# A change to a kernel

A Trainium2 kernel in Tile for eight cores. Each change is traced through the code before it is run; then its result is given, and at the end why.

## The inputs

From the reference program:

~~~python
kernel_name = 'mk_prb_d1_jaxref_r2_cb913a'
_drawn_inputs = setup_float32
def setup_float32(seed: int=0):
    np.random.seed(seed)
    _w = jnp.asarray
    def _L0_attn_setup():
        import jax, jax.numpy as jnp
        import numpy as np
        D_EMB = 512
        D_ATTN = 512
        NUM_HEADS = 16
        HEAD_DIM = D_ATTN // NUM_HEADS
        SEQ = 1024
        BS = 2
        key = jax.random.key(0)
        ks = jax.random.split(key, 6)
        s = 1.0 / np.sqrt(D_EMB)
        return {'x': jax.random.normal(ks[0], (BS, SEQ, D_EMB), dtype=jnp.float32), 'W_q': jax.random.uniform(ks[1], (D_ATTN, D_EMB), jnp.float32, -s, s), 'W_k': jax.random.uniform(ks[2], (D_ATTN, D_EMB), jnp.float32, -s, s), 'W_v': jax.random.uniform(ks[3], (D_ATTN, D_EMB), jnp.float32, -s, s), 'W_o': jax.random.uniform(ks[4], (D_ATTN, D_ATTN), jnp.float32, -s, s), 'b_o': jax.random.uniform(ks[5], (D_ATTN,), jnp.float32, -s, s)}
    _L0_attn_in = _L0_attn_setup()
    def _L0_ffn_setup():
        import jax, jax.numpy as jnp
        import numpy as np
        DIM = 512
        def _reference_tuple_inner(x, W_r, W_k, W_v, mu_r, mu_k):
            B, T, C = x.shape
            x_prev = jnp.concatenate([jnp.zeros((B, 1, C), x.dtype), x[:, :-1, :]], axis=1)
            xr = mu_r * x + (1.0 - mu_r) * x_prev
            xk = mu_k * x + (1.0 - mu_k) * x_prev
            r = jax.nn.sigmoid(jnp.einsum('btc,dc->btd', xr, W_r))
            k = jnp.einsum('btc,dc->btd', xk, W_k)
            k_act = jnp.square(jax.nn.relu(k))
            out = r * jnp.einsum('btc,dc->btd', k_act, W_v)
            new_state = x[:, -1, :]
            return (out, new_state)
        key = jax.random.key(0)
        ks = jax.random.split(key, 6)
        B, T, C = (8, 1024, DIM)
        x = jax.random.normal(ks[0], (B, T, C), dtype=jnp.float32)
        s = 1.0 / np.sqrt(C)
        W_r = jax.random.uniform(ks[1], (C, C), jnp.float32, -s, s)
        W_k = jax.random.uniform(ks[2], (C, C), jnp.float32, -s, s)
        W_v = jax.random.uniform(ks[3], (C, C), jnp.float32, -s, s)
        mu_r = jax.random.uniform(ks[4], (C,), jnp.float32)
        mu_k = jax.random.uniform(ks[5], (C,), jnp.float32)
        return {'x': x, 'W_r': W_r, 'W_k': W_k, 'W_v': W_v, 'mu_r': mu_r, 'mu_k': mu_k}
    _L0_ffn_in = _L0_ffn_setup()
    _d = {'L0_attn_x': _L0_attn_in['x'], 'L0_attn_W_q': _L0_attn_in['W_q'], 'L0_attn_W_k': _L0_attn_in['W_k'], 'L0_attn_W_v': _L0_attn_in['W_v'], 'L0_attn_W_o': _L0_attn_in['W_o'], 'L0_attn_b_o': _L0_attn_in['b_o'], 'L0_ffn_W_r': _L0_ffn_in['W_r'], 'L0_ffn_W_k': _L0_ffn_in['W_k'], 'L0_ffn_W_v': _L0_ffn_in['W_v'], 'L0_ffn_mu_r': _L0_ffn_in['mu_r'], 'L0_ffn_mu_k': _L0_ffn_in['mu_k']}
    _x0 = _d['L0_attn_x']
    _d['L0_attn_x'] = jax.random.normal(jax.random.fold_in(jax.random.key(0), 1), (4, 2048, 512), dtype=_x0.dtype)
    del _x0
    return _d
def setup_float32(seed=0):
    import zlib
    import numpy as np
    out = dict(_drawn_inputs(seed))
    spreads = {}
    factors = {'L0_attn_W_q': 6.755, 'L0_attn_W_k': 6.449, 'L0_ffn_W_r': 3.158, 'L0_ffn_mu_r': 6.455}
    for name, (base, spread) in spreads.items():
        noise = np.random.default_rng([zlib.crc32(name.encode()), seed]).standard_normal(out[name].shape)
        drawn = base * np.exp(spread * noise) if base else spread * noise
        out[name] = jnp.asarray(drawn.astype(out[name].dtype))
    for name, factor in factors.items():
        out[name] = (out[name] * factor).astype(out[name].dtype)
    return out
def setup_inputs():
    return {k: jnp.asarray(v).astype(jnp.bfloat16) for k, v in setup_float32(0).items()}
~~~

## The kernel

This version passes the check below. Parts that the changes do not touch are left out, as marked.

~~~python
import types
import numpy as np
import ml_dtypes
import concourse.bass as bass
from concourse import mybir
from concourse.libnrt import PhysicalAddress, get_dma_mask_from_physical, logical_to_physical_core_id
from concourse.kernels.custom_comms.operand import DstId, remote_transfer
BF = mybir.dt.bfloat16
F32 = mybir.dt.float32
I32 = mybir.dt.int32
OP = mybir.AluOpType
ACTF = mybir.ActivationFunctionType
# ... lines 13 to 18 left out
def exact_path(tc, ins, outs, ident_d):
    nc = tc.nc
    xf = ins["L0_attn_x"][:, :, :].rearrange("b t c -> (b t) c")
    of = outs[0][:, :, :].rearrange("b t c -> (b t) c")
    names = {"Q": "L0_attn_W_q", "K": "L0_attn_W_k", "V": "L0_attn_W_v", "O": "L0_attn_W_o", "r": "L0_ffn_W_r", "k": "L0_ffn_W_k", "v": "L0_ffn_W_v"}
    with tc.sbuf_pool(name="fb", bufs=1) as fb, tc.sbuf_pool(name="fw", bufs=2) as fw, tc.psum_pool(name="fs", bufs=1) as fs, tc.psum_pool(name="fm", bufs=2) as fm, tc.psum_pool(name="fc", bufs=2) as fc:
        ident = fb.tile([128, 128], BF, name="f_id")
        nc.sync.dma_start(out=ident[:], in_=ident_d[:, :])
        WT = {}
        for n in names:
            w = fw.tile([128, 4, 512], BF, name="f_w", tag="f_w")
            nc.sync.dma_start(out=w[:], in_=ins[names[n]][:, :].rearrange("(n p) c -> p n c", p=128))
            WT[n] = fb.tile([128, 4, 512], BF, name="f_wt" + n)
            for k in range(4):
                m = fm.tile([128, 512], BF, name="f_m", tag="f_m")
                for a in range(4):
                    nc.tensor.transpose(m[:, a * 128:(a + 1) * 128], w[:, a, k * 128:(k + 1) * 128], ident[:])
                nc.vector.tensor_copy(WT[n][:, k, :], m[:])
        mask = fb.tile([128, 4096], BF, name="f_mask")
        nc.gpsimd.memset(mask[:], 0.0)
        nc.gpsimd.affine_select(mask[:], mask[:], [[-1, 4096]], OP.is_ge, -1e9, base=2048, channel_multiplier=1)
        bo = fb.tile([128, 512], BF, name="f_bo")
        nc.sync.dma_start(out=bo[:], in_=ins["L0_attn_b_o"][:].unsqueeze(0).to_broadcast([128, 512]))
        mu = fb.tile([128, 2, 4], BF, name="f_mu")
        for i, n in enumerate(["L0_ffn_mu_r", "L0_ffn_mu_k"]):
            nc.sync.dma_start(out=mu[:, i, :], in_=ins[n][:].rearrange("(n p) -> p n", p=128))
        om = fb.tile([128, 2, 4], F32, name="f_om")
        nc.vector.tensor_scalar(om[:], mu[:], -1.0, 1.0, OP.mult, OP.add)
        xnT = fb.tile([128, 4, 2049], BF, name="f_xnT")
        nc.gpsimd.memset(xnT[:, :, 0:1], 0.0)
        QK = [fb.tile([128, 4, 2048], BF, name=f"f_qk{i}") for i in range(2)]
        V = fb.tile([128, 16, 512], BF, name="f_V")
        with tc.For_i(0, 4, 1) as b:
            for t in range(16):
                x = fw.tile([128, 512], BF, name="f_x", tag="f_x")
                nc.sync.dma_start(out=x[:], in_=xf[bass.ds(b * 2048 + t * 128, 128), :])
# ... lines 55 to 70 left out
                m = fm.tile([128, 4, 128], BF, name="f_m", tag="f_m")
                for k in range(4):
                    nc.tensor.transpose(m[:, k, :], xn[:, k * 128:(k + 1) * 128], ident[:])
                nc.vector.tensor_copy(xnT[:, :, 1 + t * 128:129 + t * 128], m[:])
            for i, n in enumerate("QK"):
                for g in range(4):
                    for c in range(4):
                        m = fm.tile([128, 512], F32, name="f_m", tag="f_m")
                        for k in range(4):
                            nc.tensor.matmul(m[:], lhsT=WT[n][:, k, g * 128:(g + 1) * 128], rhs=xnT[:, k, 1 + c * 512:513 + c * 512], start=k == 0, stop=k == 3)
                        nc.vector.tensor_copy(QK[i][:, g, c * 512:(c + 1) * 512], m[:])
            for t in range(16):
                m = fm.tile([128, 512], F32, name="f_m", tag="f_m")
                for k in range(4):
                    nc.tensor.matmul(m[:], lhsT=xnT[:, k, 1 + t * 128:129 + t * 128], rhs=WT["V"][:, k, :], start=k == 0, stop=k == 3)
                nc.vector.tensor_copy(V[:, t, :], m[:])
            with tc.For_i(0, 16, 1) as qt:
                x = fw.tile([128, 512], BF, name="f_x", tag="f_x")
                nc.sync.dma_start(out=x[:], in_=xf[bass.ds(b * 2048 + qt * 128, 128), :])
                qs = fb.tile([128, 4, 128], BF, name="f_qs")
                nc.vector.tensor_copy(qs[:], QK[0][:, :, bass.ds(qt * 128, 128)])
                xs = fb.tile([128, 4, 129], BF, name="f_xs")
                nc.vector.tensor_copy(xs[:], xnT[:, :, bass.ds(qt * 128, 129)])
                mk = fb.tile([128, 2048], BF, name="f_mk")
                nc.vector.tensor_copy(mk[:], mask[:, bass.ds(2048 - qt * 128, 2048)])
                ctx = fb.tile([128, 512], BF, name="f_ctx")
                for h in range(16):
# ... lines 98 to 101 left out
                    sm = fb.tile([128, 2048], F32, name="f_sm", tag="f_sm")
# ... lines 103 to 106 left out
                    P = fb.tile([128, 2048], BF, name="f_P", tag="f_P")
# ... lines 108 to 110 left out
                    PT = fb.tile([128, 16, 128], BF, name="f_PT", tag="f_PT")
                    for j in range(4):
                        m = fm.tile([128, 4, 128], BF, name="f_m", tag="f_m")
                        for i in range(4):
                            nc.tensor.transpose(m[:, i, :], P[:, (4 * j + i) * 128:(4 * j + i + 1) * 128], ident[:])
                        nc.vector.tensor_copy(PT[:, 4 * j:4 * j + 4, :], m[:])
                    cc = fc.tile([128, 32], F32, name="f_c", tag="f_c")
                    for t in range(16):
                        nc.tensor.matmul(cc[:], lhsT=PT[:, t, :], rhs=V[:, t, h * 32:(h + 1) * 32], start=t == 0, stop=t == 15)
                    nc.vector.tensor_scalar(ctx[:, h * 32:(h + 1) * 32], cc[:], l[:, 0:1], None, OP.mult)
                d = fb.tile([128, 4, 128], BF, name="f_d")
                nc.vector.tensor_tensor(d[:], xs[:, :, 0:128], xs[:, :, 1:129], OP.subtract)
                xx = [fb.tile([128, 4, 128], BF, name=f"f_xx{i}") for i in range(2)]
                for i in range(2):
                    for k in range(4):
                        nc.vector.scalar_tensor_tensor(xx[i][:, k, :], d[:, k, :], om[:, i, k:k + 1], xs[:, k, 1:129], OP.mult, OP.add)
                m = fm.tile([128, 512], F32, name="f_m", tag="f_m")
                for k in range(4):
                    nc.tensor.matmul(m[:], lhsT=xx[0][:, k, :], rhs=WT["r"][:, k, :], start=k == 0, stop=k == 3)
                th = fb.tile([128, 512], F32, name="f_th")
                nc.scalar.activation(th[:], m[:], ACTF.Tanh, scale=0.5)
                ka = fb.tile([128, 4, 128], BF, name="f_ka")
                kr = fb.tile([128, 128], BF, name="f_kr")
                for a in range(4):
                    m = fm.tile([128, 128], F32, name="f_m", tag="f_m")
                    for k in range(4):
                        nc.tensor.matmul(m[:], lhsT=WT["k"][:, k, a * 128:(a + 1) * 128], rhs=xx[1][:, k, :], start=k == 0, stop=k == 3)
                    nc.vector.tensor_scalar(kr[:], m[:], float(np.sqrt(0.5)), 0.0, OP.mult, OP.max)
                    nc.vector.tensor_tensor(ka[:, a, :], kr[:], kr[:], OP.mult)
                m = fm.tile([128, 512], F32, name="f_m", tag="f_m")
                for k in range(4):
                    nc.tensor.matmul(m[:], lhsT=ka[:, k, :], rhs=WT["v"][:, k, :], start=k == 0, stop=k == 3)
# ... lines 143 to 145 left out
                m = fm.tile([128, 4, 128], BF, name="f_m", tag="f_m")
                for k in range(4):
                    nc.tensor.transpose(m[:, k, :], ctx[:, k * 128:(k + 1) * 128], ident[:])
                ct = fb.tile([128, 4, 128], BF, name="f_ct")
                nc.vector.tensor_copy(ct[:], m[:])
                m = fm.tile([128, 512], F32, name="f_m", tag="f_m")
                for k in range(4):
                    nc.tensor.matmul(m[:], lhsT=ct[:, k, :], rhs=WT["O"][:, k, :], start=k == 0, stop=k == 3)
                o = fw.tile([128, 512], BF, name="f_o", tag="f_o")
                nc.vector.tensor_tensor(o[:], th[:], m[:], OP.add)
                nc.sync.dma_start(out=of[bass.ds(b * 2048 + qt * 128, 128), :], in_=o[:])
def kernel(tc, ins, outs):
    nc = tc.nc
    x, out = ins["L0_attn_x"], outs[0]
    xf = x[:, :, :].rearrange("b t c -> (b t) c")
    of = out[:, :, :].rearrange("b t c -> (b t) c")
    pid = nc.sync.partition_id()
    b0 = (pid // 2) * 2048
    half = pid % 2
# ... lines 165 to 173 left out
    tm = np.where(np.arange(128)[:, None] > np.arange(128)[None, :], -1e9, 0.0).astype(ml_dtypes.bfloat16)
    hm = np.zeros((128, 2, 2, 128), ml_dtypes.bfloat16)
    for r in range(128):
        for z in range(2):
            hm[r, 0, z, z * 64 + r % 64] = 1.0
            hm[r, 1, z, :] = tm[z * 64 + r % 64]
    hm_d = nc.inline_tensor(hm, name="hm_d")
    blocks = [(512, 512), (1024, 512), (0, 512), (1536, 256), (1792, 256)]
    import contextlib
    keep = contextlib.ExitStack()
    okp = keep.enter_context(tc.sbuf_pool(name="okp", bufs=1))
    ok = okp.tile([128, 1], I32, name="ok")
    with contextlib.ExitStack() as st:
        sb = st.enter_context(tc.sbuf_pool(name="sb", bufs=1))
        wk = st.enter_context(tc.sbuf_pool(name="wk", bufs=2))
        pp = st.enter_context(tc.sbuf_pool(name="pp", bufs=6))
        wn = st.enter_context(tc.sbuf_pool(name="wn", bufs=3))
        ps_s = st.enter_context(tc.psum_pool(name="ps_s", bufs=2))
        ps_a = st.enter_context(tc.psum_pool(name="ps_a", bufs=1))
        ps_m = st.enter_context(tc.psum_pool(name="ps_m", bufs=2))
        def T(shape, dt, name):
            return sb.tile(shape, dt, name=name)
        ET = mybir.EngineType
        ident = T([128, 128], BF, "ident")
        kmask = T([128, 2], F32, "kmask")
        hmask = T([128, 2, 2, 128], BF, "hmask")
        cmask = T([128, 512], F32, "cmask")
        xnT = T([128, 4, 2052], BF, "xnT")
        QT = T([128, 2, 2048], BF, "QT")
# ... lines 203 to 209 stand in the diff
        xb = T([128, 8, 512], BF, "xb")
        lall = T([128, 5, 4, 4, 2], F32, "lall")
        crow = T([128, 4, 512], BF, "crow")
        ones = T([128, 128], BF, "ones")
        zer = T([128, 512], BF, "zer")
        one = T([128, 1], BF, "one")
        fine = T([128, 5, 4, 4, 2], F32, "fine")
        okm = T([128, 1], BF, "okm")
        okn = T([128, 1], BF, "okn")
        LO, HI = slice(0, 64), slice(64, 128)
        ROW = [LO, HI]
        xin = {c: wk.tile([128, 4, 512], BF, name=f"xin{c}", tag="xin") for c in (1, 0, 2, 3)}
        wnat = {}
        def wload(n, name, eng, own=None):
            if own is not None:
                w = wn.tile([128, 2, 512], BF, name="wn" + n, tag="wn")
                src = ins[name][bass.ds(own * 256, 256), :]
            else:
                w = wn.tile([128, 4, 512], BF, name="wn" + n, tag="wn")
                src = ins[name][:, :]
            eng.dma_start(out=w[:], in_=src.rearrange("(n p) c -> p n c", p=128))
            wnat[n] = w
        apid = nc.scalar.partition_id()
        ahalf = apid % 2
        xr4 = lambda c: xf[bass.ds(b0 + c * 512, 512), :].rearrange("(n p) c -> p n c", p=128)
# ... lines 235 to 238 left out
        nc.scalar.dma_start(out=ident[:], in_=ident_d[:, :])
        wload("Q", "L0_attn_W_q", nc.scalar, ahalf)
        wload("K", "L0_attn_W_k", nc.scalar, ahalf)
        nc.sync.dma_start(out=xin[0][:], in_=xr4(0))
        wload("V", "L0_attn_W_v", nc.sync, half)
        nc.gpsimd.dma_start(out=kmask[:], in_=km_d[:, :])
        nc.gpsimd.memset(V[:, :, :, 32:33], 1.0)
        nc.gpsimd.memset(xnT[:, :, 0:2], 0.0)
# ... lines 247 to 252 left out
        def load_late():
            for c in (2, 3):
                nc.sync.dma_start(out=xin[c][:], in_=xr4(c))
            for i, name in enumerate(["L0_ffn_mu_r", "L0_ffn_mu_k"]):
                nc.sync.dma_start(out=mur[:, i, :], in_=ins[name][:].rearrange("(n p) -> p n", p=128))
            nc.sync.dma_start(out=bo[:], in_=ins["L0_attn_b_o"][:].unsqueeze(0).to_broadcast([128, 512]))
            for t, (q0, n) in zip(xoff, blocks):
                nc.sync.dma_start(out=xb[:, t:t + n // 256, :], in_=xf[bass.ds(b0 + half * (n // 2) + q0, n // 2), :].rearrange("(n p) c -> p n c", p=128))
        post = []
        def misc(shape, dt=F32):
            return ps_m.tile(shape, dt, name="misc", tag="misc")
        def evac(o, i, eng=None):
            if eng == "act":
                nc.scalar.copy(out=o, in_=i)
            elif eng == "post":
                post.append(lambda: nc.scalar.copy(out=o, in_=i))
            else:
                nc.vector.tensor_copy(o, i)
        def mm(z, o, lhsT, rhs, start, stop):
            nc.tensor.matmul(o, lhsT=lhsT, rhs=rhs, start=start, stop=stop, skip_group_check=True, tile_position=(64 * z, 0))
        def big(o, lhsT, rhs, start, stop):
            nc.tensor.matmul(o, lhsT=lhsT, rhs=rhs, start=start, stop=stop, skip_group_check=True)
        def wt_units(n, eng=None):
            cols = wcols(n)
            step = 1024 // cols
            def u(k0):
                m = misc([128, step, cols], BF)
                for kk in range(step):
                    for a in range(cols // 128):
# ... lines 282 to 287 stand in the diff
            xn = wk.tile([128, 4, 512], BF, name="xn", tag="xn")
            def stats(t):
                s6 = wk.tile([128, 6], F32, name="s6", tag="s6")
                nc.vector.bn_stats(s6[:], xin[c][:, t, :])
                nc.vector.bn_aggr(mv[:, t, :], s6[:])
            def rstd():
                v = wk.tile([128, 4], F32, name="v", tag="rv")
                y = wk.tile([128, 4], F32, name="y", tag="ry")
                a = wk.tile([128, 4], F32, name="a", tag="ra")
                nc.vector.tensor_scalar(v[:], mv[:, :, 1], 1e-5, None, OP.add)
                yi, vi = y[:].bitcast(I32), v[:].bitcast(I32)
                nc.vector.tensor_scalar(yi, vi, 1, None, OP.logical_shift_right)
                nc.vector.tensor_scalar(yi, yi, -1, 0x5F3759DF, OP.mult, OP.add)
                for it in range(2):
                    nc.vector.tensor_tensor(a[:], y[:], y[:], OP.mult)
                    nc.vector.scalar_tensor_tensor(a[:], a[:], -0.5, v[:], OP.mult, OP.mult)
                    o = rs if it == 1 else y
# ... lines 305 to 318 stand in the diff
                for k in range(4):
                    big(m[:], WT[n][:, k, g * 128:(g + 1) * 128], xnT[:, k, p0:p0 + 512], k == 0, k == 3)
                sl = slice(c * 512, c * 512 + 512)
                if n == "Q":
                    evac(QT[:, g, sl], m[:], eng)
                else:
                    kt = wk.tile([128, 512], BF, name="kt", tag="kt")
                    evac(kt[:], m[:], "act" if eng == "act" else None)
                    for v in range(2):
                        nc.vector.tensor_scalar(KV2[v][:, g, sl], kt[:], kmask[:, v:v + 1], None, OP.mult)
            def vproj(t2, eng=eng):
                m = misc([128, 2, 8, 32])
                for tt in range(2):
                    p0 = 2 + c * 512 + (2 * t2 + tt) * 128
                    for k in range(4):
                        big(m[:, tt].rearrange("p h d -> p (h d)"), xnT[:, k, p0:p0 + 128], WT["V"][:, k, :], tt == 0 and k == 0, k == 3)
                evac(V[:, 4 * c + 2 * t2:4 * c + 2 * t2 + 2, :, 0:32], m[:], eng)
            return types.SimpleNamespace(stats=stats, rstd=rstd, norm=norm, tr=tr, proj=proj, v=vproj)
        def max_units():
            us = []
            cn = wn.tile([128, 4, 4, 128], BF, name="cn", tag="wn")
            cm = wk.tile([128, 4, 4, 2], F32, name="cm", tag="cm", bufs=1)
            us.append(lambda: nc.gpsimd.memset(cn[:], 0.0))
            for p in range(4):
                g, v = p // 2, p % 2
                for qts in ((0, 2), (1,), (3,)):
                    def u(p=p, g=g, v=v, qts=qts):
                        b = [misc([128, 512]) for _ in range(2)]
                        o = 0
                        for qt in qts:
                            nk = (qt + 1) * 128
                            for z in range(2):
                                mm(z, b[z][:, o:o + nk], QT[ROW[z], g, qt * 128:qt * 128 + 128], KV2[v][ROW[z], g, 0:nk], o == 0, True)
                            o += nk
                        for z in range(2):
                            o = 0
                            for qt in qts:
                                nk = (qt + 1) * 128
                                j = wk.tile([128, 512], BF, name="j", tag="junk", bufs=1)
                                nc.vector.tensor_tensor_reduce(j[:, 0:nk], b[z][:, o:o + nk], cmask[:, 512 - nk:512], 1.0, -3e38, OP.add, OP.max, accum_out=cm[:, p, qt, z:z + 1])
                                o += nk
                    us.append(u)
            def u2(p0):
                for p in (p0, p0 + 1):
                    nc.vector.tensor_scalar(cn[:, p, :, 0:65:64], cm[:, p, :, :], -1.0, None, OP.mult)
                m = misc([128, 2, 4, 128], BF)
                for p in range(2):
                    for qt in range(4):
                        nc.tensor.transpose(m[:, p, qt, :], cn[:, p0 + p, qt, :], ident[:])
                evac(crow[:, p0:p0 + 2, :], m[:].rearrange("q p t r -> q p (t r)"))
# ... lines 369 to 372 left out
        def ffn_units(bi):
            q0, n = blocks[bi]
            no = n // 2
            nt = no // 128
            xo = wk.tile([128, 4, 260], BF, name="xo", tag="xo")
            d = wk.tile([128, 4, 256], BF, name="d", tag="d", bufs=1)
            xx = [wk.tile([128, 4, 256], BF, name=f"xx{i}", tag=f"xx{i}") for i in range(2)]
            ka = wk.tile([128, 4, 256], BF, name="ka", tag="ka")
            th = wk.tile([128, 2, 512], F32, name="th", tag="th", bufs=1)
            Ft = wk.tile([128, 2, 512], BF, name="Ft", tag="Ft", bufs=4)
            F_t[bi] = Ft
            def load():
                nc.sync.dma_start(out=xo[:, :, 0:no + 1], in_=xnT[:, :, bass.ds(half * no + (q0 + 1), no + 1)])
            def diff(k):
                nc.gpsimd.tensor_tensor(d[:, k, 0:no], xo[:, k, 0:no], xo[:, k, 1:no + 1], OP.subtract)
            def mix(i, k):
                nc.vector.tensor_scalar(xx[i][:, k, 0:no], d[:, k, 0:no], omu[:, i, k:k + 1], None, OP.mult)
                nc.gpsimd.tensor_tensor(xx[i][:, k, 0:no], xx[i][:, k, 0:no], xo[:, k, 1:no + 1], OP.add)
            def bias(t, h):
                sl = slice(256 * h, 256 * h + 256)
                nc.gpsimd.tensor_tensor(xb[:, xoff[bi] + t, sl], xb[:, xoff[bi] + t, sl], bo[:, sl], OP.add)
# ... lines 394 to 400 stand in the diff
                m = misc([128, na, no])
# ... lines 402 to 415 stand in the diff
            return types.SimpleNamespace(load=load, diff=diff, mix=mix, bias=bias, r=rproj, k=kproj, v=vproj, nt=nt, nk=4 * no // 512)
        def consts():
            nc.vector.tensor_scalar(omu[:], mur[:], -1.0, 1.0, OP.mult, OP.add)
        CT = [wk.tile([128, 2, 2, n // 2], BF, name=f"ct{i}", tag="ct") for i, (q0, n) in enumerate(blocks)]
        CX = [T([128, 2, 2, n // 2], BF, f"cx{i}") for i, (q0, n) in enumerate(blocks)]
        wide = lambda i: 514 if i == 4 else 512
# ... lines 422 to 429 stand in the diff
                    me = arm.logical % 8
                    ts = []
                    for h in range(2):
                        pd = (ps & ~1) | h
                        sel = bits(get_dma_mask_from_physical(ps, pd))
                        sel = sel[:8] if h == 0 else sel[-8:]
                        ts.append(remote_transfer(dst_ids=[DstId(rid=arm.pa.rid, pnc=PhysicalAddress.from_phys(pd).pnc)], dma_engine_mask=sum(1 << e for e in sel), remote_sem=sx[bi].sem, src=CT[bi][:, h], dst=CX[bi][:, me % 2]))
                    cc.remote_dma_fused(ts)
                cc.wait_inc(sx[bi], 16, acquire=[CX[bi][:]], expected_ns=1500)
            def gather(bi):
                q0, n = blocks[bi]
                for arm in tc.SwitchCoreId([mybir.EngineType.Pool, mybir.EngineType.SP], n=512):
# ... lines 442 to 445 left out
                    cc.remote_dma(OG[bi][:, me, :, :], OO[bi][:], remote_sem=sg[bi], pid=PhysicalAddress.from_phys(pd).pnc, routing_id=arm.pa.rid, dma_engine_mask=sum(1 << e for e in sel))
                    if me == 0:
                        cc.wait_inc(sg[bi], 64, acquire=[OG[bi][:, :, :, :]])
                        ov = of.rearrange("(b r) c -> b r c", b=4)[:, q0:q0 + n, :].rearrange("b (h t p) c -> p b h t c", h=2, p=128)
                        for b in range(4):
                            nc.sync.dma_start(out=ov[:, b], in_=OG[bi][:, 2 * b:2 * b + 2, :, 0:512])
            ctxs = {}
            def ctr(bi):
                q0, n = blocks[bi]
                nq, no = n // 128, n // 2
                ctx = ctxs[bi]
                m = misc([128, 2, 2, no], BF)
                for e in range(nq):
                    for g in range(2):
                        hf, off = divmod(e * 128, no)
                        nc.tensor.transpose(m[:, hf, g, off:off + 128], ctx[:, e, g * 128:(g + 1) * 128], ident[:])
                evac(CT[bi][:], m[:])
                exch(bi)
# ... lines 464 to 470 stand in the diff
            end = {}
            units = []
            LAT = 130.0
            def add(name, fn, deps=(), pe=1052.0, mode=128, chain=(), nb=1, pre=0.0):
                units.append(types.SimpleNamespace(name=name, fn=fn, deps=list(deps), pe=pe, mode=mode, chain=list(chain), nb=nb, pre=pre))
            def ready(u):
                return max([0.0] + [end[d] + l for d, l in u.deps]) if all(d in end for d, l in u.deps) else 1e18
            def issue(u):
                t0 = ck["pe"]
                u.fn()
                units.remove(u)
                t = ready(u)
# ... lines 483 to 491 left out
                for e, d in u.chain:
# ... lines 493 to 496 left out
                end[u.name] = t + LAT
                return ck["pe"] - t0
            def pick(only=None):
                for u in [u for u in units if not u.pe]:
                    e = u.chain[0][0] if u.chain else None
# ... lines 502 to 514 left out
            def force(names):
                any(n not in end for n in names) and print('DBGF', round(ck['pe']/1000,1), [n for n in names if n not in end])
                only = set(names)
                for u in reversed(units):
                    if u.name in only:
                        only.update(d for d, l in u.deps)
                while any(n not in end for n in names):
                    u = pick(only)
                    if u:
                        issue(u)
                    else:
                        ck["pe"] += 100.0
                    flush()
# ... lines 528 to 530 left out
            def make_steps(bi):
                q0, n = blocks[bi]
                nkt = (q0 + n) // 128
                order = list(range(q0 // 128, nkt)) + list(range(q0 // 128))
# ... lines 535 to 537 left out
            S, acc, Pt, tS, tP = {}, {}, {}, {}, {}
            sfree, accf = [0.0, 0.0], [0.0]
            def geo(st):
                q0, n = blocks[st[0]]
                tiles = []
                for j, kt in enumerate(st[2]):
# ... lines 544 to 548 left out
            def sstep(st):
# ... lines 550 to 553 left out
                m = ps_s.tile([128, 2, 512], F32, name="S", tag="S")
                S[st] = m
                t = max(ck["pe"], sfree.pop(0))
                for a, (i, lo, cb, dia) in enumerate(tiles):
# ... lines 558 to 572 left out
            def expstep(st):
# ... lines 574 to 578 left out
                nc.scalar.activation(P[:, :, lo0:hi0], S.pop(st)[:, :, lo0:hi0], ACTF.Exp, bias=(0.0 if exact else -SHIFT), scale=SCALE)
# ... lines 580 to 593 left out
            def pvstep(st):
# ... lines 595 to 605 left out
                for a, (i, lo, cb, dia) in enumerate(tiles):
# ... lines 607 to 611 left out
                if last:
                    t1 = wk.tile([128, 4, 2, 33], F32, name="t1", tag="t1")
                    t2 = wk.tile([128, 4, 2, 33], F32, name="t2", tag="t2")
                    rl = wk.tile([128, 4, 2], F32, name="rl", tag="rl")
                    nc.vector.tensor_copy(t1[:, 0:nq], acc[p][1][:, 0:nq])
                    nc.vector.tensor_tensor(t2[:, 0:nq], acc[p][0][:, 0:nq], t1[:, 0:nq], OP.add)
                    nc.vector.tensor_scalar(lall[:, bi, p, 0:nq, :], t2[:, 0:nq, :, 32], 1e-37, None, OP.max)
                    nc.vector.reciprocal(rl[:, 0:nq], lall[:, bi, p, 0:nq, :])
                    for hh in range(2):
                        h = 4 * g + v + 2 * hh
                        nc.vector.tensor_tensor(ctx[:, 0:nq, h * 32:h * 32 + 32], t2[:, 0:nq, hh, 0:32], rl[:, 0:nq, hh:hh + 1].to_broadcast([128, nq, 32]), OP.mult)
# ... lines 623 to 625 left out
                    if p == 3:
                        end[f"ctx{bi}"] = ck["dve"] + LAT
                ck["pe"] = t
            def spin(n):
                b = misc([128, 512])
                for _ in range(n):
                    big(b[:, 0:256], zer[:, 0:128], zer[:, 0:256], True, True)
            with tc.manual_schedule(engines={ET.PE, ET.Activation, ET.DVE}):
                spin(18)
                p1 = prep_units(1, "act")
                p0 = prep_units(0, 'post')
                for t in range(4):
                    p1.stats(t)
                for n in "QK":
                    for u in wt_units(n, "act"):
                        u()
                p1.rstd()
                spin(5)
                for t2 in range(2):
# ... lines 645 to 651 stand in the diff
                p0.rstd()
                p1.proj("K", 0)
                for t in range(4):
                    p0.norm(t)
                for u in wt_units("V", "act"):
# ... lines 657 to 662 stand in the diff
                def add_ln(c, pu, dep=()):
                    for t in range(4):
                        add(f"s{c}{t}", lambda t=t: pu.stats(t), dep, pe=0.0, chain=[("dve", 750.0)])
                    add(f"rs{c}", pu.rstd, [(f"s{c}{t}", 0) for t in range(4)], pe=0.0, chain=[("dve", 1700.0)])
                    for t in range(4):
                        add(f"n{c}{t}", lambda t=t: pu.norm(t), [(f"rs{c}", 0)], pe=0.0, chain=[("dve", 323.0)])
                def add_tr(c, pu):
                    for t2 in range(2):
                        add(f"tr{c}{t2}", lambda t2=t2: pu.tr(t2), [(f"n{c}{2 * t2}", 0), (f"n{c}{2 * t2 + 1}", 0)], pe=856.0, chain=[("dve", 670.0)])
                def add_p(c, pu, what):
# ... lines 673 to 682 stand in the diff
                    q0 = blocks[bi][0]
                    c = q0 // 512
                    old = [(f"fr{prevf[0]}0", 0), (f"fk{prevf[0]}0", 0)] if prevf[0] is not None else []
                    prevf[0] = bi
                    add(f"fl{bi}", f.load, [(f"tr{c}1", 2000)] + ([(f"tr{c - 1}1", 2000)] if c and q0 % 512 == 0 else []) + old + dep, pe=0.0)
                    for k in range(4):
                        add(f"fd{bi}{k}", lambda k=k: f.diff(k), [(f"fl{bi}", 3000)], pe=0.0, chain=[("pool", 623.0)])
                    for i in range(2):
                        for k in range(4):
                            add(f"f{'mn'[i]}{bi}{k}", lambda i=i, k=k: f.mix(i, k), [(f"fd{bi}{k}", 0), ("consts", 0)], pe=0.0, chain=[("dve", 196.0), ("pool", 623.0)])
                    for t in range(f.nt):
                        for h in range(2):
                            add(f"fb{bi}{t}{h}", lambda t=t, h=h: f.bias(t, h), [(f"fn{bi}{k}", 0) for k in range(4)], pe=0.0, chain=[("pool", 623.0)])
# ... lines 696 to 716 stand in the diff
                add_ln(2, p2)
                add("mx0", mx[0], pe=0.0, chain=[("pool", 1000.0)])
                add("Q1b", lambda: p1.proj("Q", 1, "post"), chain=[("act", 478.0)])
                add("K1b", lambda: p1.proj("K", 1, "post"), chain=[("dve", 598.0), ("dve", 526.0)])
                add_p(0, p0, "K1")
# ... lines 722 to 733 stand in the diff
                        add_p(0, p0, "Q1")
# ... lines 735 to 741 stand in the diff
                add_o(0)
                add("mx14", mx[14], [(f"mx{k}", 0) for k in range(7, 13)], pe=856.0, chain=[("dve", 598.0)], pre=250.0)
                add_tr(3, p3)
                f1 = add_fl(1)
                add_ctr(1)
                add_p(3, p3, "K0 Q0 V0 V1")
                add_f(1, f1)
                add_o(1)
                add_p(3, p3, "K1 Q1")
                f2 = add_fl(2)
                add_ctr(2)
                add_f(2, f2)
                add_o(2)
                f3 = add_fl(3)
                add_ctr(3)
                add_f(3, f3)
                add_o(3)
                f4 = add_fl(4)
                add_f(4, f4)
                need = {1: ["Q02", "K02", "V12"], 2: ["mx13", "ctr0"], 3: ["K03", "Q03", "V13", "ctr1"], 4: ["ctr2"]}
                allst = [s for b in range(5) for s in make_steps(b)]
                EVERY = [900.0, 900.0, 1500.0, 1400.0, 1400.0]
                def before(st):
                    bi, p, i, first, last = st
                    if bi == 0 and i[0] < 4:
                        force(["K00"])
                    elif p == 2 and first:
                        force({0: ["Q1b", "K1b", "K10"], 1: ["K12", "Q12"], 2: ["mx14"], 3: ["K13", "Q13"], 4: []}[bi])
                    elif p == 0 and first and bi:
                        force(need[bi])
                pend = []
                hold = [0]
                def pv_one():
                    st = pend.pop(0)
                    if st[0] == 0 and st[2][0] < 4:
                        force(["V10"])
                    pvstep(st)
                sstep(allst[0])
                p1.v(0, "post")
                p1.v(1, "post")
                since = 0.0
                for k, st in enumerate(allst):
                    if k + 1 < len(allst):
                        before(allst[k + 1])
                    since += expstep(st)
                    if st[3]: print('DBG', st, {k:round(v/1000,1) for k,v in ck.items()}, [u.name for u in units][:8])
                    flush()
                    pend.append(st)
                    nxt = allst[k + 1] if k + 1 < len(allst) else None
                    if nxt and sfree[0] <= ck["pe"] + 50.0:
                        sstep(nxt)
# ... lines 793 to 809 left out
                force([u.name for u in units])
                ctr(4)
# ... lines 812 to 815 left out
                oproj(4, 0)
                gather(4)
                nc.vector.tensor_reduce(okn[:], OG[4][:, :, 0, 512], mybir.AxisListType.X, OP.min)
                m = misc([128, 512])
                big(m[0:1, 0:1], okn[:], one[:], True, True)
                nc.vector.tensor_copy(ok[0:1, 0:1], m[0:1, 0:1])
    good = nc.values_load(ok[0:1, 0:1], min_val=0, max_val=128)
    with tc.If(good < 128):
        exact_path(tc, ins, outs, ident_d)
    keep.close()
~~~

## The check

Each version is built for the chip and then run in the instruction-level simulator with its race detector on. The run must end, and the outputs must be finite and agree with the reference within bounds. A version can fail by a data race, a semaphore race, a deadlock, NaN or inf, wrong values, a read of memory that it has not written, or a refusal by the build. The simulator fills memory that was never written with NaN and refuses most reads of bytes that still belong to an earlier tile. Tile gives a tile its slot at its first write; tiles of one tag take their slots in the order in which the code first writes them, while other ready work may be reordered; a deadlock over slots is found when the kernel is built.

## Change 1, to the kernel above

~~~diff
--- before.py
+++ after.py
@@ -203,7 +203,12 @@
         KV2 = [T([128, 2, 2048], BF, "KA"), T([128, 2, 2048], BF, "KB")]
         V = T([128, 16, 8, 33], BF, "V")
         wcols = lambda n: 512 if n in "orkv" else 256
-        WT = {n: T([128, 4, wcols(n)], BF, "wt" + n) for n in "QKVorkv"}
+        WT = {n: T([128, 4, wcols(n)], BF, "wt" + n) for n in "QKV"}
+        wmine = T([128, 4, 2, 128], BF, "wmine")
+        wall = T([128, 8, 4, 2, 128], BF, "wall")
+        SH = {"r": 0, "k": 1, "v": 2, "o": 3}
+        def wrow(n, k):
+            return wall[:, (k // 2)::2, SH[n], k % 2, :]
         mur = T([128, 2, 4], BF, "mu")
         omu = T([128, 2, 4], F32, "omu")
         bo = T([128, 512], BF, "bo")
@@ -282,6 +287,20 @@
                         nc.tensor.transpose(m[:, kk, a * 128:(a + 1) * 128], wnat[n][:, a, (k0 + kk) * 128:(k0 + kk + 1) * 128], ident[:])
                 evac(WT[n][:, k0:k0 + step, :], m[:], eng)
             return [lambda k0=k0: u(k0) for k0 in range(0, 4, step)]
+        def wload_shared():
+            w = wn.tile([128, 4, 256], BF, name="wns", tag="wn")
+            for i, name in enumerate(["L0_ffn_W_r", "L0_ffn_W_k", "L0_ffn_W_v", "L0_attn_W_o"]):
+                nc.sync.dma_start(out=w[:, i, :], in_=ins[name][bass.ds((pid // 2) * 128, 128), bass.ds(half * 256, 256)])
+            wnat["shared"] = w
+        def wt_shared():
+            m = misc([128, 4, 2, 128], BF)
+            for i in range(4):
+                for k in range(2):
+                    nc.tensor.transpose(m[:, i, k, :], wnat["shared"][:, i, k * 128:(k + 1) * 128], ident[:])
+            evac(wmine[:], m[:])
+            f = lambda t, q: t[:].rearrange(q)
+            cc.remote_dma_broadcast_einops(f(wall, "p r n k c -> p r (n k c)"), f(wmine, "p n k c -> p (n k c)"), remote_sem=sw, repeat="R p f -> S p R f")
+            cc.wait_inc(sw, 16, acquire=[wall[:]], expected_ns=8000)
         def prep_units(c, eng=None):
             mv = wk.tile([128, 4, 2], F32, name="mv", tag="mv")
             rs = wk.tile([128, 4], F32, name="rs", tag="rs")
@@ -305,14 +324,13 @@
                     nc.vector.scalar_tensor_tensor(o[:], a[:], 1.5, y[:], OP.add, OP.mult)
             def norm(t):
                 nc.vector.tensor_scalar(xn[:, t, :], xin[c][:, t, :], mv[:, t, 0:1], rs[:, t:t + 1], OP.subtract, OP.mult)
-            def tr(t2, engs=(None, None)):
+            def tr(t2):
                 m = misc([128, 4, 256], BF)
                 for k in range(4):
                     for tt in range(2):
                         nc.tensor.transpose(m[:, k, tt * 128:(tt + 1) * 128], xn[:, 2 * t2 + tt, k * 128:(k + 1) * 128], ident[:])
                 p0 = 2 + c * 512 + t2 * 256
-                for h, e in enumerate(engs):
-                    evac(xnT[:, 2 * h:2 * h + 2, p0:p0 + 256], m[:, 2 * h:2 * h + 2], e)
+                evac(xnT[:, :, p0:p0 + 256], m[:])
             def proj(n, g, eng=eng):
                 m = misc([128, 512])
                 p0 = 2 + c * 512
@@ -394,7 +412,7 @@
             def rproj(t):
                 m = misc([128, 512])
                 for k in range(4):
-                    big(m[:], xx[0][:, k, t * 128:(t + 1) * 128], WT["r"][:, k, :], k == 0, k == 3)
+                    big(m[:].rearrange("p (a c) -> p a c", a=4), xx[0][:, k, t * 128:(t + 1) * 128], wrow("r", k), k == 0, k == 3)
                 post.append(lambda: nc.scalar.activation(th[:, t, :], m[:], ACTF.Tanh, scale=0.5))
             def kproj(h):
                 na = 512 // no
@@ -402,14 +420,14 @@
                 for aa in range(na):
                     a = na * h + aa
                     for k in range(4):
-                        big(m[:, aa, :], WT["k"][:, k, a * 128:(a + 1) * 128], xx[1][:, k, 0:no], aa == 0 and k == 0, k == 3)
+                        big(m[:, aa, :], wall[:, 2 * a + k // 2, SH["k"], k % 2, :], xx[1][:, k, 0:no], aa == 0 and k == 0, k == 3)
                 kr = wk.tile([128, 4, 256], BF, name="kr", tag="kr")
                 nc.vector.tensor_scalar(kr[:, 0:na, 0:no], m[:], float(np.sqrt(0.5)), 0.0, OP.mult, OP.max)
                 nc.vector.tensor_tensor(ka[:, na * h:na * h + na, 0:no], kr[:, 0:na, 0:no], kr[:, 0:na, 0:no], OP.mult)
             def vproj(t):
                 m = misc([128, 512])
                 for k in range(4):
-                    big(m[:], ka[:, k, t * 128:(t + 1) * 128], WT["v"][:, k, :], k == 0, k == 3)
+                    big(m[:].rearrange("p (a c) -> p a c", a=4), ka[:, k, t * 128:(t + 1) * 128], wrow("v", k), k == 0, k == 3)
                 nc.vector.scalar_tensor_tensor(th[:, t, :], th[:, t, :], 1.0, m[:], OP.add, OP.mult)
                 for h in range(2):
                     nc.gpsimd.tensor_tensor(Ft[:, t, 256 * h:256 * h + 256], th[:, t, 256 * h:256 * h + 256], xb[:, xoff[bi] + t, 256 * h:256 * h + 256], OP.add)
@@ -422,8 +440,8 @@
         OO = [wk.tile([128, n // 256, wide(i)], BF, name=f"oo{i}", tag="oo") for i, (q0, n) in enumerate(blocks)]
         OG = [nc.dram_tensor(f"og{i}", [128, 8, n // 256, 512], BF) if i < 3 else T([128, 8, n // 256, wide(i)], BF, f"og{i}") for i, (q0, n) in enumerate(blocks)]
         nc.gpsimd.memset(OG[4][:, :, :, 512:514], 1.0)
-        with tc.collective(replica_groups=[list(range(8))], shared_outs=[t[:] for t in CX] + [t[:, :, :, :] for t in OG], sems=10) as cc:
-            sx, sg = cc.sems[:5], cc.sems[5:]
+        with tc.collective(replica_groups=[list(range(8))], shared_outs=[wall[:]] + [t[:] for t in CX] + [t[:, :, :, :] for t in OG], sems=11) as cc:
+            sx, sg, sw = cc.sems[:5], cc.sems[5:10], cc.sems[10]
             def exch(bi):
                 for arm in tc.SwitchCoreId([mybir.EngineType.Pool], n=512):
                     ps = arm.pa.phys
@@ -464,7 +482,7 @@
             def oproj(bi, t):
                 m = misc([128, 512])
                 for k in range(4):
-                    big(m[:], CX[bi][:, k // 2, k % 2, t * 128:(t + 1) * 128], WT["o"][:, k, :], k == 0, k == 3)
+                    big(m[:].rearrange("p (a c) -> p a c", a=4), CX[bi][:, k // 2, k % 2, t * 128:(t + 1) * 128], wrow("o", k), k == 0, k == 3)
                 nc.vector.tensor_tensor(OO[bi][:, t, 0:512], m[:], F_t[bi][:, t, :], OP.add)
             ck = dict(pe=0.0, act=0.0, dve=0.0, pool=0.0)
             banks = [0.0, 0.0]
@@ -645,7 +663,7 @@
                     p1.norm(2 * t2)
                     p1.norm(2 * t2 + 1)
                     p0.stats(t2)
-                    p1.tr(t2, (None, "act"))
+                    p1.tr(t2)
                 p0.stats(2)
                 p0.stats(3)
                 p1.proj("Q", 0)
@@ -657,6 +675,8 @@
                     u()
             with tc.manual_schedule(engines={ET.PE, ET.Activation, ET.DVE, ET.Pool}):
                 load_late()
+                wload_shared()
+                end["Ls"] = 0.0
                 end.update({"n00": 0.0, "n02": 0.0, "n01": 0.0, "tr10": 0.0})
                 end["n03"] = 500.0
                 end["tr11"] = 0.0
@@ -673,10 +693,6 @@
                     for w in what.split():
                         fn = (lambda w=w: pu.v(int(w[1]))) if w[0] == "V" else (lambda w=w: pu.proj(w[0], int(w[1])))
                         add(f"{w}{c}", fn, [(f"tr{c}0", 0), (f"tr{c}1", 0)], chain=[("dve", 598.0), ("dve", 526.0)] if w[0] == "K" else [("act", 478.0)])
-                def add_w(n, name, dep):
-                    add(f"L{n}", lambda: wload(n, name, nc.sync), dep, pe=0.0)
-                    for k, u in enumerate(wt_units(n)):
-                        add(f"w{n}{k}", u, [(f"L{n}", 4000)], pe=856.0, chain=[("dve", 598.0)])
                 prevf = [None]
                 def add_fl(bi, dep=[]):
                     f = ffn_units(bi)
@@ -696,21 +712,22 @@
                     return f
                 def add_f(bi, f):
                     for t in range(f.nt):
-                        add(f"fr{bi}{t}", lambda t=t: f.r(t), [(f"fm{bi}{k}", 0) for k in range(4)] + [("wr0", 0), ("wr1", 0)], chain=[("act", 478.0)])
+                        add(f"fr{bi}{t}", lambda t=t: f.r(t), [(f"fm{bi}{k}", 0) for k in range(4)] + [("ws", 10000)], chain=[("act", 478.0)])
                     for h in range(f.nk):
-                        add(f"fk{bi}{h}", lambda h=h: f.k(h), [(f"fn{bi}{k}", 0) for k in range(4)] + [("wk0", 0), ("wk1", 0)], chain=[("dve", 602.0), ("dve", 335.0)])
+                        add(f"fk{bi}{h}", lambda h=h: f.k(h), [(f"fn{bi}{k}", 0) for k in range(4)] + [("ws", 10000)], chain=[("dve", 602.0), ("dve", 335.0)])
                     for t in range(f.nt):
-                        add(f"fv{bi}{t}", lambda t=t: f.v(t), [(f"fk{bi}{h}", 0) for h in range(f.nk)] + [(f"fr{bi}{t}", 0), (f"fb{bi}{t}0", 0), (f"fb{bi}{t}1", 0), ("wv0", 0), ("wv1", 0)], chain=[("dve", 602.0), ("pool", 1246.0)])
+                        add(f"fv{bi}{t}", lambda t=t: f.v(t), [(f"fk{bi}{h}", 0) for h in range(f.nk)] + [(f"fr{bi}{t}", 0), (f"fb{bi}{t}0", 0), (f"fb{bi}{t}1", 0), ("ws", 10000)], chain=[("dve", 602.0), ("pool", 1246.0)])
                 def add_ctr(bi):
                     add(f"ctr{bi}", lambda: ctr(bi), [(f"ctx{bi}", 0)], pe=856.0 * blocks[bi][1] / 512, chain=[("dve", 598.0)])
                 def add_o(bi):
                     nt = blocks[bi][1] // 256
                     for t in range(nt):
-                        add(f"o{bi}{t}", lambda t=t: oproj(bi, t), [(f"ctr{bi}", 5500), (f"fv{bi}{t}", 0), ("wo0", 0), ("wo1", 0)], chain=[("dve", 602.0)])
+                        add(f"o{bi}{t}", lambda t=t: oproj(bi, t), [(f"ctr{bi}", 5500), (f"fv{bi}{t}", 0), ("ws", 10000)], chain=[("dve", 602.0)])
                     add(f"g{bi}", lambda: gather(bi), [(f"o{bi}{t}", 0) for t in range(nt)], pe=0.0)
                 mx = max_units()
                 def add_mx(k, dep):
                     add(f"mx{k}", mx[k], [(d, 0) for d in dep], pe=[263.0, 131.0, 263.0][(k - 1) % 3], mode=64, chain=[("dve", [1340.0, 670.0, 1204.0][(k - 1) % 3])], nb=2)
+                add("ws", wt_shared, [("Ls", 3500)], pe=856.0, chain=[("dve", 598.0)])
                 add_tr(0, p0)
                 add_p(0, p0, "K0 V0 V1")
                 p2 = prep_units(2, "post")
@@ -722,12 +739,9 @@
                 add_tr(2, p2)
                 add_p(2, p2, "K0 Q0 V0 V1 K1 Q1")
                 add("consts", consts, [("V12", 0)], pe=0.0, chain=[("dve", 80.0)])
-                add_w("r", "L0_ffn_W_r", [("V10", 4000)])
-                add_w("k", "L0_ffn_W_k", [("V10", 6000)])
                 f0 = add_fl(0, [("V12", 0)])
                 add_ctr(0)
                 add_p(0, p0, "Q0")
-                add_w("v", "L0_ffn_W_v", [("wr0", 0), ("wr1", 0)])
                 for k in range(1, 7):
                     add_mx(k, ("Q00", "K00"))
                     if k == 2:
@@ -735,7 +749,6 @@
                 p3 = prep_units(3)
                 add_ln(3, p3, [("Q10", 0)])
                 add("mx13", mx[13], [(f"mx{k}", 0) for k in range(7)], pe=856.0, chain=[("dve", 598.0)], pre=250.0)
-                add_w("o", "L0_attn_W_o", [("wk0", 0), ("wk1", 0)])
                 add_f(0, f0)
                 for k in range(7, 13):
                     add_mx(k, ("Q10", "K10"))
~~~

### Trace

1. The hunks in order.
- `WT` keeps Q, K, V. New: `wmine` [128,4,2,128], `wall` [128,8,4,2,128], `SH`, `wrow`.
- `wload_shared` puts four DMAs into a tag-"wn" tile. `wt_shared` does eight transposes into a misc bank, one copy to `wmine`, a broadcast into `wall`, and a wait on `sw`.
- `tr` evacuates with one DVE copy; its caller drops the argument.
- `rproj`, `kproj`, `vproj`, `oproj` read `wall`.
- `shared_outs` gains `wall`; `sems` goes from 10 to 11.
- Units `L*` and `w*` go; `ws` comes, with `end["Ls"]`.

2. Are the weights in `wall` the ones that `WT` held? Core r loads rows `(pid // 2) * 128` and columns `half * 256`. After the transpose, `wall[p, r, n, kk, d]` = W_n[(r//2)·128+d, (r%2)·256+kk·128+p]. The old `WT[n][p, k, a·128+d]` was W_n[a·128+d, k·128+p], so r = 2a + k//2 and kk = k%2. `wrow("r", 0)` takes r = 0,2,4,6 with kk 0; k=1 takes the same ranks with kk 1; k=3 takes 1,3,5,7 with kk 1. `kproj` with a=3, k=3 reads `wall[:, 7, 1, 1, :]`. All agree, and SH matches the load order r, k, v, o.

3. Are the operands legal? `wrow` is [128, 4, 128], 512 moving columns, partition dim first. The output `"p (a c) -> p a c"` is 512 fp32, one 2 KiB bank. The transpose tile `misc([128, 4, 2, 128], BF)` is 1024·2 = 2048 B, also one bank, and each transpose writes 128 contiguous BF elements, an even run. In `kproj` the stationary slice is 128 contiguous columns. The start flags are unchanged. Nothing is illegal here.

4. Can the "wn" tag block? It has three slots: Q, K, V fill them. The fourth first write is the DMA into `wns` from `wload_shared()`, which needs Q's slot; Q's last readers are the transposes issued in the first schedule block. The fifth is `cn`, written by `mx0`, needing K's slot, whose transposes are also issued there. `wt_shared` frees `wns`. The removed r, k, v, o tiles leave no waiter behind. No cycle is visible.

5. Do the units still resolve? `fr`, `fk`, `fv`, `o` now depend on `("ws", 10000)`, and `ws` on `("Ls", 3500)` with `end["Ls"] = 0.0`. `ws` is added before its users, so the reversed walk in `force` reaches it. No printed dependency still names `wr0`, `wk0`, `wv0` or `wo0`.

6. Who orders the remote writes into `wall` with the matmuls? The only writer is the broadcast from eight cores, and `cc.wait_inc(sw, 16, acquire=[wall[:]])` is traced before any unit that depends on `ws`. Does 16 mean everything has landed? In `exch`, two senders with 8 engines each give the wait of 16; in `gather`, 8·8 = 64. For the broadcast, 8 senders over 8 destinations with 16 engines would leave 2 engines per destination, so 8·2 = 16. The helper's engine split is not printed; the count is consistent but not proved. `sw` is `cc.sems[10]`, disjoint from `[:5]` and `[5:10]`. The source `wmine` is written once by `evac` and never again.

7. `tr` loses the ScalarE half: `evac(xnT[:, :, p0:p0 + 256], m[:])` covers the same 4×256 elements from a single bank, now with one reader engine. Values are unchanged.

8. Does it still fit in SBUF? Removed: four `WT` of 4·512·2 = 4096 B, 16384 in all. Added: `wall` 8·4·2·128·2 = 16384 and `wmine` 2048. "wn" stays at 4096 per slot because of `cn`. Net +2048 B per partition. Small tiles already carry `bufs=1` and three `OG` live in DRAM, so a sum is due.

9. Pool `sb`, bytes: ident 256, kmask 8, hmask 1024, cmask 2048, xnT 16416, QT 8192, KV2 16384, V 8448, WT 6144, wmine 2048, wall 16384, mur and omu 48, bo 1024, xb 8192, lall and fine 1280, crow 4096, ones 256, zer 1024, one, okm and okn 6, CX 3·2048+2·1024 = 8192, OG[3] 8192, OG[4] 8224. The sum is 117886.

10. Pool `wk`, two buffers unless marked: xin 8192, xn 8192, statistics about 240, kt 2048, cm 128, junk 1024, xo 4160, d 2048, xx0 and xx1 8192, ka 4096, th 4096, Ft 8192, kr 4096, ct 4096, oo 4096, t1 and t2 4224, rl 64. That is 67184. The `ctx` allocation is left out, but it is transposed as [128, nq, 256] against a BF identity, 2048 B. `need` forces `ctr0` only at block 2, so blocks 0 and 1 are live together: at least 4096. `wk` comes to 71280.

11. `pp` has six slots; its tile line is left out, but `P[:, :, lo0:hi0]` mirrors S at [128, 2, 512] and meets BF `V`, giving 2048 each, 12288. `wn` is 3·4096 = 12288. Total: 117886 + 71280 + 24576 = 213742 B, plus padding of a couple of hundred bytes.

12. The Trainium skill's SBUF page gives 224 KiB per partition less 16 KiB of descriptor scratch, about 208 KiB = 212992 B. The new total is over by some 750 B before padding. The old total, 211694, was under by 1298. So the old version fits, and the added 2048 B of `wmine` crosses the line. Left-out tiles could only raise the sum; a smaller scratch reservation would lower the bar, and that is not printed.

13. Weighing. Layout, operands, slots and dependencies close. The count of 16 on `sw` is plausible yet rests on an unseen helper. The space sum overshoots narrowly, on two inferred tile sizes, and would be met at build before any run. The forecast is that the build refuses the kernel for lack of SBUF; if the reservation is smaller than assumed, a pass is likely, with the broadcast into `wall` as its riskiest access, closed by `cc.wait_inc(sw, 16, acquire=[wall[:]], expected_ns=8000)`.

Verdict before the run: the build refuses it (chance of passing: 42 in 100).

### Result

The version was refused by the build.

~~~text
ValueError: Not enough space for pool "wn" with 12 kb per partition, max_allocated=0 in MemoryType.SB. There was 10.8125 kb per partition left
Pool allocated at kernel.py:206
~~~

## Trying a fix

Step 12 found this fault; its shortfall is really 12 - 10.8125 = 1.1875 kb. After the change only `cn` fills a 4096 B slot of "wn"; `wnQ`, `wnK`, `wnV` and `wns` take 2048 B. A tag of its own brings the pool to 4 + 3·2 = 10 kb.

~~~diff
--- before.py
+++ after.py
@@ -355,5 +355,5 @@
         def max_units():
             us = []
-            cn = wn.tile([128, 4, 4, 128], BF, name="cn", tag="wn")
+            cn = wn.tile([128, 4, 4, 128], BF, name="cn", tag="cn", bufs=1)
             cm = wk.tile([128, 4, 4, 2], F32, name="cm", tag="cm", bufs=1)
             us.append(lambda: nc.gpsimd.memset(cn[:], 0.0))
~~~

Pool "wn" falls to 10 kb against 10.8125 kb left, so 0.8125 kb stays free. `cn` has one tile and one buffer, so no slot wait is added, and `wns` still follows the issued transposes of `wnQ`. The refusal hid everything at run time: the broadcast into `wall` is now first exercised. Its eight pushes of 2 match the wait for 16, but the helper's layout is not printed. A pass is likely. Chance of passing: 80 in 100.

The patched version read memory that it had not written, or went out of bounds.

~~~text
concourse.bass_interp.WorkerFailure: Worker process crashed during simulation: 1 (exit code 1), 2 (exit code 1), 3 (exit code 1), 4 (exit code 1), 5 (exit code 1), 6 (exit code 1), 7 (exit code 1), 8 (exit code 1)
Worker 1 raised RuntimeError: Attempt to read data for sbuf tensor V_129 (id: 15) accessed memory that's partially uninitialized
(The other workers' errors are in this exception's `raised`, and on stderr.)
~~~

### A second try, on top of the first

The run shows the first try's cause cured: the kernel builds, and a fault that the refusal hid now shows. Workers 1 to 8 fail; worker 1 read unwritten bytes of `V`. In block 0, `pv_one` forces only "V10" before key tiles 0 to 3. "V10" depends on `tr00` and `tr01`, not on "V00", which writes tiles 0 and 1, so the forced pick likely skips "V00". The change queued "ws" ahead of these units with 856.0 of modelled PE time, which likely left "V00" pending there. A repair must force both halves. A copy queued in `post` must also be emitted before the read; `force` flushes nothing when both names are in `end`, hence `flush()`. The `need` table has the same slip for "V02" and "V03".

~~~diff
--- before.py
+++ after.py
@@ -772,5 +772,5 @@
                 f4 = add_fl(4)
                 add_f(4, f4)
-                need = {1: ["Q02", "K02", "V12"], 2: ["mx13", "ctr0"], 3: ["K03", "Q03", "V13", "ctr1"], 4: ["ctr2"]}
+                need = {1: ["Q02", "K02", "V02", "V12"], 2: ["mx13", "ctr0"], 3: ["K03", "Q03", "V03", "V13", "ctr1"], 4: ["ctr2"]}
                 allst = [s for b in range(5) for s in make_steps(b)]
                 EVERY = [900.0, 900.0, 1500.0, 1400.0, 1400.0]
@@ -788,5 +788,6 @@
                     st = pend.pop(0)
                     if st[0] == 0 and st[2][0] < 4:
-                        force(["V10"])
+                        force(["V00", "V10"])
+                        flush()
                     pvstep(st)
                 sstep(allst[0])
~~~

Tiles 0 to 3 of `V` are now projected and their copies emitted before block 0 reads them, and chunks 2 and 3 get the same cover. No space or semaphore count changes. The forced order shifts later units, so another gap in the modelled schedule could appear, and the broadcast into `wall` may still hold a fault. `flush` is not printed, which leaves some doubt; a pass is more likely than not. Chance of passing: 77 in 100.

The patched version passed the check.

The run confirms that the kernel builds and that `V` is written before its reads; the patched version was not run on a chip. The patch cures both faults. It gives up the slot that `cn` shared under the tag "wn", leaving 0.8125 kb free, and some freedom in ordering units. That "V00" was skipped rests on left-out scheduling lines; the message names only `V`, and a copy still waiting in `post` would give the same message. The added `flush()` and the "V02" and "V03" entries were not tested alone, so their need is not proven.

## Why change 1 failed

The rule for space: each tag costs its slot count times its largest tile, and the pools open at the same time must together fit in a partition. What protected the earlier kernel was the absence of `wmine`: with its 2048 B free, the last SBUF pool fitted with 832 B to spare.

The build's refusal hid a second fault. `force` waits only for the named units and issues what they depend on; it does not ensure that any other unit is issued. Each unit that writes what a consumer reads must therefore be issued already or be forced, by name or through a dependency, and its copy must have been emitted from `post`. Tile orders a read after the writes that the code has already traced; it cannot order it after a unit that the Python scheduler has not yet called. The block 0 read of key tiles 0 to 3 of `V` needs both halves of the chunk, and the code named one. Before the change, the modelled times likely had "V00" issued by then; the edges did not require it. Queueing `ws` first moved those times, and the missing name most likely came to matter.

On a chip. The build refuses this version, so no program exists and nothing reaches a chip.

The trace in hindsight. The forecast of a refusal was right. Steps 8 to 12 decided it: the net +2048 B recounts, as do the sums 117886, 67184 and 213742.

The message puts the shortfall at 1216 B, where step 12 had some 750 B before padding. Against the 208 KiB of step 12, the remaining 466 B likely lie in padding, in the 4 B tile `ok` of pool `okp` that the sum leaves out, in tiles not printed or only inferred, or in that 208 KiB being only approximate. The sizes of `P` and `ctx` in steps 10 and 11 were inferred from left-out lines.

The second fault went unforeseen. Step 5 asked whether the named dependencies resolve, not whether each reader names all its writers, and step 13 took the broadcast into `wall` for the riskiest access. The statement of step 13 that the dependencies close was false: nothing ensured that every write of `V` was traced before its read. The doubt of step 6 about `sw` closes: in a repeat push each of 8 senders adds 2, giving 16, and the patched version passed with that count.

To carry over. When a change moves weights into a new shared buffer plus a staging tile, subtract the tiles it removes and add up all SBUF pools open at the same time in bytes, slot counts included. When it also adds a unit to a modelled schedule, check that every unit that writes a reader's data is sure to be issued, and any deferred copy emitted, before the read is traced, since an order that came only from modelled times can shift.
